# A change to a kernel

A Trainium2 kernel in raw Bass. Each change is traced through the code before it is run; then its result is given, and at the end why.

## The inputs

From the reference program:

~~~python
kernel_name = 'mk_gnn_ffn_d1_gnn_r32_de2da1'
~~~

The reference program's inputs, by name, type and shape:

~~~text
x: float32 [3125, 256]
src: int32 [53125]
dst: int32 [53125]
L0_gnn_W_proj1: float32 [256, 256]
L0_gnn_b_proj1: float32 [256]
L0_gnn_W_l1: float32 [256, 256]
L0_gnn_b_l1: float32 [256]
L0_gnn_W_r1: float32 [256, 256]
L0_gnn_W_proj2: float32 [256, 256]
L0_gnn_b_proj2: float32 [256]
L0_gnn_W_l2: float32 [256, 256]
L0_gnn_b_l2: float32 [256]
L0_gnn_W_r2: float32 [256, 256]
L0_ffn_W_fx: float32 [256, 512]
L0_ffn_b_fx: float32 [512]
L0_ffn_W_x: float32 [256, 512]
L0_ffn_b_x: float32 [512]
L0_ffn_W_slice: float32 [64, 64]
L0_ffn_b_slice: float32 [64]
L0_ffn_W_q: float32 [64, 64]
L0_ffn_W_k: float32 [64, 64]
L0_ffn_W_v: float32 [64, 64]
L0_ffn_W_out: float32 [512, 256]
L0_ffn_b_out: float32 [256]
L0_ffn_temperature: float32 [1, 8, 1, 1]
~~~

## The kernel

This version passes the check below. Parts that the changes do not touch are left out, as marked.

~~~python
from contextlib import ExitStack
import concourse.bass as bass
from concourse import mybir
ALU = mybir.AluOpType
ACT = mybir.ActivationFunctionType
AX_X = mybir.AxisListType.X
F32 = mybir.dt.float32
F16 = mybir.dt.float16
I32 = mybir.dt.int32
U32 = mybir.dt.uint32
P = 128
C = 256
KC = C // P
class Chain:
# ... lines 15 to 20 left out
    def loop(self, passes, per):
        self.done = passes * per
        self.start, self.per = self.n, per
    def end(self, passes):
        assert self.n == self.start + self.per, (self.n - self.start, self.per)
        self.n, self.done = self.start + passes * self.per, 0
def kernel_body(nc, x, src, dst, Wp1, bp1, Wl1, bl1, Wr1, Wp2, bp2, Wl2, bl2, Wr2,
                        W_fx, b_fx, W_xT, b_xT, W_slice, b_slice, W_q, W_k, W_v, W_out, b_out,
                        temperature, out):
    N = x.shape[0]
    E = src.shape[0]
    TN = 125
    T = N // TN
    D5 = 5
    Q = N // D5
# ... lines 36 to 38 left out
    KEYS = T * D5
    CT = 4
    CN = CT * TN
    CH = T // CT
    H, G = temperature.shape[1], W_slice.shape[1]
    D = W_slice.shape[0]
# ... lines 45 to 47 left out
    assert T * TN == N and Q * D5 == N and ROW * TN == E and CH * CT + 1 == T and TN == 5 * T
    assert C == 2 * P and H * G == 4 * P and D == 64 and G == 64
    SUB = 4
    GC = CN // D5 // SUB
    GROUPS = CH * GC + TN // D5 // SUB + 1
    assert GC * SUB * D5 == CN and (GROUPS - 1) * SUB + 1 == Q and GC == T
    OH_SLOT = [q % 3 for q in range(GC - 1)] + [1]
    OH_AGE = [4, 2, 4] + [3] * (GC - 4) + [2]
# ... lines 56 to 63 stand in the diff
    RG = 5
    ROUNDS = ROW // RG
    GT = 5
    assert ROUNDS * RG == ROW and E % N == 0 and T % GT == 0
    g_sum_dram = nc.dram_tensor("g_sum_scratch", (T, TN, 2 * C), F32, kind="Internal").ap()
    g_y_dram = nc.dram_tensor("g_y_scratch", (N, 2 * C), F16, kind="Internal").ap()
# ... lines 70 to 73 left out
    xp_dram = nc.dram_tensor("xp_scratch", (N, 2 * C), F16, kind="Internal").ap()
    x1_dram = nc.dram_tensor("x1_scratch", (T, TN, C), F32, kind="Internal").ap()
    cnt_dram = nc.dram_tensor("cnt_scratch", (N,), F32, kind="Internal").ap()
# ... lines 77 to 79 left out
    with ExitStack() as ctx:
        def sb(name, shape, dt=F32):
            return ctx.enter_context(nc.sbuf_tensor(name, shape, dt))
        def sem(name):
            return ctx.enter_context(nc.semaphore(name))
        adj = sb("adj", [P, T, N + 1], F16)
        adj_words = T * (N + 1) // 2
        y = sb("y", [P, T, 2 * C], F16)
        ps = ctx.enter_context(nc.psum_tensor("ps", [P, 8, 512], F32))
# ... lines 89 to 97 left out
        key_t = sb("key_t", [P, Q + 3], F16)
        low_t = sb("low_t", [P, Q + 3], F16)
# ... lines 100 to 156 left out
        cnt = r.take([TN, T])
# ... lines 158 to 175 left out
        y_half = r.take([TN, 2, 2 * C], F16)
# ... lines 177 to 185 left out
        iota_low = r.take([P, P, 2], F16)
        iota_key = r.take([P, KEYS, 2], F16)
        oh_low = r.take([P, 3 * SUB // 2, P, 2], F16)
        oh_key = r.take([P, 3 * SUB // 2, KEYS, 2], F16)
# ... lines 190 to 210 left out
        f_ones_row = r.take([1, TN])
# ... lines 212 to 231 left out
        wo = r.take([D, H, C])
        bo = r.take([1, C])
# ... lines 234 to 248 left out
        osT = r.take([D, HG])
        t_sb = r.take([P, PAIRS, C])
        w_st = r.take([P, 2, PAIRS, TN])
# ... lines 252 to 254 left out
        consts, dve_consts = sem("consts"), sem("dve_consts")
# ... lines 256 to 259 left out
        keys_ready, turned, tables_ready = sem("keys_ready"), sem("turned"), sem("tables_ready")
        rt_row, rt_done, rt_ready, fold_done, fold_ready, fold_stored = (sem(n) for n in (
            "rt_row", "rt_done", "rt_ready", "fold_done", "fold_ready", "fold_stored"))
        cnt_out, cnt_in, rcnt_ready = sem("cnt_out"), sem("cnt_in"), sem("rcnt_ready")
        cnt_rows_ready, total_done, covered_ready = sem("cnt_rows_ready"), sem("total_done"), sem("covered_ready")
# ... lines 265 to 270 left out
        oh_ready, built, stored = sem("oh_ready"), sem("built"), sem("adj_stored")
# ... lines 272 to 296 left out
        w_st_ready, out_done, out_ready = sem("w_st_ready"), sem("out_done"), sem("out_ready")
# ... lines 298 to 300 left out
        def _(sp):
            def load_x(t, par):
                sp.dma_start(x_in[:, par, :], x_t[bass.ds(t, 1)].rearrange("a p c -> p (a c)")).then_inc(x_loaded[par], 16)
            def store_xr(n, par):
                sp.wait_ge(xr_ready[0], n + 1)
                sp.dma_start(xr_dram[bass.ds(n, 1)].rearrange("a p c -> p (a c)"), xr_o[:, par, :]).then_inc(xr_stored[0][par], 16)
            def load_layer(Wp, Wr, Wl, bp, bl, done):
# ... lines 308 to 310 left out
                sp.dma_start(bias_l[:, :], bl.rearrange("(a c) -> a c", a=1).to_broadcast([P, C])).then_inc(done, 16)
# ... lines 312 to 327 left out
            def load_and_store(i, par):
                t, m = 2 * i + 6 - par, 2 * i + 2 - par
                sp.wait_ge(xn_ready, 2 * i + 5 - par)
                load_x(t, par)
                store_xr(m, par)
            with sp.Fori(0, 2) as i:
                load_and_store(i, 1)
                load_and_store(i, 0)
# ... lines 336 to 348 stand in the diff
                if not first:
                    if k == 0:
                        sp.wait_ge(x_turned[1], n - CT + 1)
                    else:
                        sp.wait_ge(x1_stored[j], 16 * chunk)
                sp.dma_start(o_t[:, j, :], (xr_dram, xr2_dram)[k][bass.ds(n, 1)].rearrange("a p c -> p (a c)")).then_inc(xr_loaded[k][j], 16)
# ... lines 355 to 365 left out
            with sp.Fori(1, CH) as ch:
# ... lines 367 to 375 left out
            def load_res(n, j, first):
                if not first:
                    sp.wait_ge(x1_ready, n - CT + 1)
                sp.dma_start(x_res[:, j, :], x_t[bass.ds(n, 1)].rearrange("a p c -> p (a c)")).then_inc(res_loaded[j], 16)
# ... lines 380 to 394 left out
            sp.wait_ge(fold_stored, 32)
            sp.dma_start(wxs, wxs_dram).then_inc(slice_w_in, 16)
            sp.dma_start(bxs, bxs_dram).then_inc(slice_w_in, 16)
            def load_f(t, j, first):
                if not first:
                    sp.wait_ge(f_xn_ready, t - R + 1)
                sp.dma_start(f_in[:, j, :], x1_dram[bass.ds(t, 1)].rearrange("a p c -> p (a c)")).then_inc(f_loaded[j], 16)
# ... lines 402 to 408 left out
            sp.dma_start(wo, W_out.rearrange("(h d) c -> d h c", d=D)).then_inc(mid_w_in, 16)
            sp.dma_start(bo, b_out.rearrange("(a c) -> a c", a=1)).then_inc(mid_w_in, 16)
# ... lines 411 to 415 left out
            def load_out(t, par, first):
                if not first:
                    sp.wait_ge(out_ready, t - 1)
                sp.dma_start(y_in[:, par, :], x1_dram[bass.ds(t, 1)].rearrange("a p c -> p (a c)")).then_inc(out_in[par], 16)
# ... lines 420 to 426 left out
        def _(pool):
# ... lines 428 to 430 left out
            pool.iota(thr, [[T, TN]], base=0, channel_multiplier=0, **small).then_inc(consts, 1)
            pool.iota(base5, [[D5, 5]], base=0, channel_multiplier=T, **small)
            pool.iota(own, [[1, T]], base=0, channel_multiplier=T, **small).then_inc(consts, 1)
            pool.affine_select(out=ident[:, :], in_=ones, compare_op=ALU.is_equal, fill=0.0, base=0,
                               pattern=[[-1, P]], channel_multiplier=1).then_inc(consts, 1)
            pool.iota(iota_low, [[1, P], [0, 2]], base=0, channel_multiplier=0, **small)
            pool.iota(iota_key, [[1, KEYS], [0, 2]], base=1, channel_multiplier=0, **small)
            pool.memset(key_t[:, Q:Q + 3], 0.0)
            pool.memset(eps, EPS_LN)
            pool.memset(low_t[:, Q:Q + 3], 0.0).then_inc(consts, 1)
            pool.wait_ge(r0_ready, 1)
            pool.indirect_dma_start(picked, None, dst.rearrange("(p k) -> p k", k=ROW),
                                    bass.IndirectOffsetOnAxis(ap=r0_i.bitcast(U32), axis=0)).then_inc(row_in, 16)
            dst_1, src_1 = dst.rearrange("(e a) -> e a", a=1), src.rearrange("(e a) -> e a", a=1)
            pool.wait_ge(start_ready, 1)
            pool.indirect_dma_start(coarse, None, dst_1,
                                    bass.IndirectOffsetOnAxis(ap=start_i.bitcast(U32), axis=0)).then_inc(coarse_in, 16)
            pool.wait_ge(fine_ready, 1)
            for i in range(5):
                at = bass.IndirectOffsetOnAxis(ap=start5_i[:, i, 0:1].bitcast(U32), axis=0)
# ... lines 451 to 459 left out
            pool.wait_ge(covered_ready, 1)
            is_covered = pool.value_load(covered[0:1, 0:1], min_val=0, max_val=1)
            with pool.If(is_covered == 1):
# ... lines 463 to 468 stand in the diff
                general_tables(0)
                pool.dma_start(g_y_dram.rearrange("(t p) c -> p t c", p=TN), y[0:TN, :, :]).then_inc(g_y_out, 16)
                pool.iota(g_node, [[TN, T]], base=0, channel_multiplier=1, **small).then_inc(g_node_ready, 1)
                pieces = dst.rearrange("(s n) -> s n", n=N)
                pool.dma_start(g_all_i, pieces[0:1].to_broadcast([TN, N])).then_inc(g_all_in, 16)
                with pool.Fori(1, E // N) as s_:
                    pool.wait_ge(g_all_used, s_)
                    pool.dma_start(g_all_i, pieces[bass.ds(s_, 1)].to_broadcast([TN, N])).then_inc(g_all_in, 16)
                pool.wait_ge(g_y_out, 16)
            pool.nop()
            def general_gathers(k):
                table = g_y_dram if k == 0 else xp_dram
                def sweep(s_):
                    chunk = (T // GT) * k + s_
                    def group(i, slot):
                        u = ROW * chunk + RG * i + slot
                        pool.wait_ge(g_free, u + 2)
                        pool.wait_ge(g_idx_ready, u + 2 * k + 2)
                        pool.tensor_copy(g_idx[:, (slot + 1) % RG, 0:1], g_src[:, bass.ds(RG * i + slot + 1, 1)]
                                         ).then_inc(g_idx_ready, 1)
                        pool.indirect_dma_start(g_rows[:, slot, :], None, table,
                                                bass.IndirectOffsetOnAxis(ap=g_idx[:, slot, 0:1].bitcast(U32), axis=0)
                                                ).then_inc(g_in[slot], 16)
                    with pool.Fori(0, ROUNDS) as i:
                        for slot in range(RG):
                            group(i, slot)
                    pool.wait_ge(g_sum_ready, chunk + 1)
                    pool.dma_start(g_sum_dram[bass.ds(GT * s_, GT)].rearrange("t p c -> p t c"), g_sum).then_inc(g_sum_out, 16)
                with pool.If(is_covered == 1):
                    pool.nop()
                with pool.Else():
                    if k:
                        pool.wait_ge(stored, GROUPS)
# ... lines 502 to 518 left out
            def store_2(n, par, half=True):
                pool.wait_ge(lo_ready[1], n + 1)
                pool.dma_start(xp_t[bass.ds(n, 1)].rearrange("a p c -> p (a c)"),
                               y_half[:, par, :] if half else y[0:TN, LAST, :]).then_inc(y_half_stored[par], 16)
                pool.wait_ge(xr_ready[1], n + 1)
                pool.dma_start(xr2_dram[bass.ds(n, 1)].rearrange("a p c -> p (a c)"), xr_o[:, par, :]).then_inc(xr_stored[1][par], 16)
# ... lines 525 to 536 left out
            def store_x1(n, j):
                pool.wait_ge(stats2_ready, n + 1)
                pool.dma_start(x1_dram[bass.ds(n, 1)].rearrange("a p c -> p (a c)"), o_t[:, j, :]).then_inc(x1_stored[j], 16)
# ... lines 540 to 554 left out
            def quotient(t, j, first):
# ... lines 556 to 558 left out
                pool.tensor_tensor(f_w[:, j, :].rearrange("p (h g) -> p h g", h=H), f_e[:, j, :].rearrange("p (h g) -> p h g", h=H),
                                   f_rs[:, j, :].unsqueeze(2).to_broadcast([TN, H, G]), ALU.mult).then_inc(fw_ready, 1)
# ... lines 561 to 566 left out
            def store_out(t, par):
                pool.wait_ge(out_ready, t + 1)
                pool.dma_start(out_t[bass.ds(t, 1)].rearrange("a p c -> p (a c)"), y_o[:, par, :]).then_inc(out_stored[par], 16)
# ... lines 570 to 576 left out
        def _(pe):
# ... lines 578 to 584 left out
            def project(k, n, par):
                pe.wait_ge(hT_ready[k], n + 1)
                if not isinstance(n, int) or n >= 1:
# ... lines 588 to 593 left out
                if not isinstance(n, int) or n >= 1:
# ... lines 595 to 598 left out
            def times_wl(k, n, par):
                pe.wait_ge(xpT_ready[k], n + 1)
                if not isinstance(n, int) or n >= 1:
# ... lines 602 to 605 left out
            def front(n, par):
                if not isinstance(n, int) or n < T:
                    turn(0, n, xn[:, par, :])
                if not isinstance(n, int) or n >= 2:
# ... lines 610 to 615 stand in the diff
            front(0, 0)
            pe.wait_ge(weights_in, 16 * 5)
            for n in range(1, 5):
                front(n, n % 2)
            pe.wait_ge(fold_in, 16 * 5)
            for kc in range(KC):
                for h in range(H):
                    last = pe.matmul(ps[:, kc, h * G:(h + 1) * G], wxT[:, h, kc * P:(kc + 1) * P], wsl, start=True, stop=True)
            for h in range(H):
                last = pe.matmul(ps[0:1, 2, h * G:(h + 1) * G], bxT[:, h:h + 1], wsl, start=True, stop=True)
# ... lines 626 to 629 left out
            for n in range(5, 8):
                front(n, n % 2)
            pe.wait_ge(fold_ready, 2)
            for i in range(5):
                pe.wait_ge(keys_ready, i + 1)
                if i >= 3:
                    pe.wait_ge(tables_ready, 2 * (i - 2))
# ... lines 637 to 665 stand in the diff
                    pe.wait_ge(sq_done[k], n - 1)
                if k == 0 and not general:
                    pe.wait_ge(stored, GC * ch + -(-T * (j + 1) // SUB) if not isinstance(n, int) or n < LAST else GROUPS)
                if general:
                    pe.wait_ge(g_sum_in[j], 16 * (ch + 1 + k * (CH + (j == 0))))
                    pe.matmul(ps[0:TN, j % 2, :], ident[0:TN, 0:TN], g_ring[0:TN, j, :], start=True, stop=True).then_inc(agg_done[k], 1)
                for t in range(T):
                    if not general:
                        if k == 1 and isinstance(n, int) and n == 0:
# ... lines 675 to 677 left out
                                pe.wait_ge(y_in2[t // 8], 16)
                        last = pe.matmul(ps[0:TN, j % 2, :], adj[0:TN, t, bass.ds(TN * n, TN)], y[0:TN, t, :],
                                         start=(t == 0), stop=(t == LAST))
                        if t == LAST:
# ... lines 682 to 689 stand in the diff
                            s = T * j + t
                            if s % SUB == 0 and s // SUB < groups:
                                count(GC * ch + LEAD + s // SUB, LEAD + s // SUB)
                            if nexts and t == TURN_AT:
                                turn(1, CT * (ch - 1) + j, o_t[:, j, :])
                            if nexts and t == PROJECT_AT:
                                project(1, CT * (ch - 1) + j, j % 2)
                            if nexts and t == WL_AT:
                                times_wl(1, CT * (ch - 1) + j, j % 2)
                        sum_tile(0, ch, j, general, steps)
                chunk(0, GC, False)
                pe.wait_ge(w2_in, 16 * 5)
                chunk(1, GC, True)
                with pe.Fori(2, CH - 1) as ch:
                    chunk(ch, GC, True)
                chunk(CH - 1, GROUPS - GC * (CH - 1) - LEAD, True)
# ... lines 706 to 730 left out
            def general_sweeps(k):
                def sweep(s_):
                    chunk = (T // GT) * k + s_
                    def group(i, slot, first=False, final=False):
                        pe.wait_ge(g_in[slot], 16 * (ROUNDS * chunk + i + 1))
                        pe.wait_ge(g_oh_ready, ROW * chunk + RG * i + slot + 1)
# ... lines 737 to 776 left out
            def logits(t, j):
# ... lines 778 to 780 left out
                to = ps[0:TN, 4 if j % 2 == 0 else 7, :]
                for kc in range(KC):
                    pe.matmul(to, f_xT[:, j, kc, :], wxs[:, kc, :], start=(kc == 0), stop=False)
                pe.matmul(to, f_ones_row, bxs, start=False, stop=True).then_inc(lg_done, 1)
# ... lines 785 to 832 left out
            for h in range(H):
                hs = slice(h * G, (h + 1) * G)
                last = pe.matmul(ps[0:G, 6, h * D:(h + 1) * D], tokT[:, hs], wv, start=True, stop=True)
# ... lines 836 to 838 left out
            for h in range(H):
                hs = slice(h * G, (h + 1) * G)
                last = pe.matmul(ps[0:G, 7, hs], qT[:, hs], kT[:, hs], start=True, stop=True)
            last.then_inc(mid_pe, 1)
            pe.wait_ge(mid_dve, 6)
            for h in range(H):
                last = pe.transpose(ps[0:G, 4, h * G:(h + 1) * G], a_w[:, h, :], ident[0:G, 0:G])
# ... lines 846 to 848 left out
            for h in range(H):
                last = pe.matmul(ps[0:D, 5, h * G:(h + 1) * G], v_sb[:, h * D:(h + 1) * D], aT[:, h * G:(h + 1) * G],
                                 start=True, stop=True)
            last.then_inc(mid_pe, 1)
            pe.wait_ge(mid_dve, 8)
# ... lines 854 to 860 stand in the diff
                if not first:
# ... lines 862 to 869 stand in the diff
            outputs(2, 0, False)
            with pe.Fori(0, (T - 3) // 2) as i:
                outputs(2 * i + 3, 1, False)
                outputs(2 * i + 4, 0, False)
        @block.scalar
        def _(act):
# ... lines 876 to 878 left out
            def turned_x(k, n, par):
                act.wait_ge(x_turned[k], n + 1)
                if not isinstance(n, int) or n >= 2:
                    act.wait_ge(xr_done[k], n - 1)
                act.activation(hT[:, par].rearrange("p k n -> p (k n)"), ps[:, 4, 0:KC * TN], ACT.Copy).then_inc(hT_ready[k], 1)
            def projected(k, n, par):
                act.wait_ge(xpT_done[k], n + 1)
                if not isinstance(n, int) or n >= 2:
# ... lines 887 to 890 left out
            def high(k, n, to):
                act.wait_ge(y_done[k], n + 1)
                act.activation(to, ps[0:TN, 6, 0:C], ACT.Copy).then_inc(hi_ready[k], 1)
            def table(i, at, to):
                act.wait_ge(turned, i + 1)
                act.activation(to[:, 0:Q].rearrange("e (p i) -> e i p", i=5)[:, i, :], ps[:, i % 3, at:at + TN],
                               ACT.Copy).then_inc(tables_ready, 1)
            def front(n, par):
                if not isinstance(n, int) or n < T:
                    turned_x(0, n, par)
                if not isinstance(n, int) or n >= 2:
                    high(0, n - 2, y[0:TN, bass.ds(n - 2, 1), 0:C].rearrange("p a c -> p (a c)"))
                if not isinstance(n, int) or n + 2 < T:
# ... lines 904 to 909 stand in the diff
            std_of(1, 1)
            for n in range(8):
                front(n, n % 2)
            for i in range(5):
# ... lines 914 to 933 stand in the diff
            def norms(k, ch, tiles):
                act.wait_ge(sq_done[k], CT * ch + tiles)
                act.activation(nrm[:, 0:tiles], ss[:, 0:tiles], ACT.Sqrt).then_inc(nrm_ready[k], 1)
            def half_high(n, par, stores):
# ... lines 938 to 958 stand in the diff
                            turned_x(1, CT * (ch - 1) + j, j % 2)
                        if nexts and t == PROJECT_AT:
                            projected(1, CT * (ch - 1) + j, j % 2)
                        if nexts and t == WL_AT:
                            half_high(CT * (ch - 1) + j, j % 2, 2 * (ch - 1) + j // 2)
            chunk(0, GC, False)
            act.wait_ge(xr_done[0], T)
            act.wait_ge(w2_in, 16 * 5)
            chunk(1, GC, True)
            with act.Fori(2, CH - 1) as ch:
                chunk(ch, GC, True)
            chunk(CH - 1, GROUPS - GC * (CH - 1) - LEAD, True)
# ... lines 971 to 1003 left out
            def f_turned(t, j):
# ... lines 1005 to 1007 left out
                act.activation(f_xT[:, j].rearrange("p k n -> p (k n)"), ps[:, 5, 0:KC * TN], ACT.Copy).then_inc(f_xT_ready, 1)
# ... lines 1009 to 1011 left out
            def w_turned(t):
                act.wait_ge(wT_done, t + 1)
                act.activation(w_tr[:, :, bass.ds(TN * t, TN)], ps[:, 6, 0:PAIRS * TN].rearrange("p (k n) -> p k n", k=PAIRS),
                               ACT.Copy).then_inc(wT_ready, 1)
# ... lines 1016 to 1032 left out
            act.activation(sT[:, 0, :], ps[:, 4, :], ACT.Copy).then_inc(mid_act, 1)
            act.wait_ge(mid_pe, 3)
            act.activation(qT, ps[0:D, 4, :], ACT.Copy).then_inc(mid_act, 1)
            act.wait_ge(mid_pe, 5)
            act.activation(v_sb, ps[0:G, 6, :], ACT.Copy).then_inc(mid_act, 1)
# ... lines 1038 to 1040 left out
        def _(dve):
            c = Chain(dve, dve_steps)
            def later(n, m):
                return not isinstance(n, int) or n >= m
# ... lines 1045 to 1053 left out
            def norm_x(n, par):
                dve.wait_ge(std_ready, n + 1)
                if later(n, 1):
                    dve.wait_ge(xn_ready, n)
                c.link(dve.reciprocal(rstd, std[:, par:par + 1]))
                if later(n, 2):
                    dve.wait_ge(x_turned[0], n - 1)
                dve.tensor_scalar(xn[:, par, :], x_in[:, par, :], mv[:, par, 0:1], rstd, ALU.subtract, ALU.mult).then_inc(xn_ready, 1)
            def low(k, n, half):
                dve.wait_ge(hi_ready[k], n + 1)
                dve.tensor_tensor(half[:, C:2 * C], ps[0:TN, 6, 0:C], half[:, 0:C], ALU.subtract).then_inc(lo_ready[k], 1)
            def add_bias(k, n, par, stores):
                dve.wait_ge(xr_done[k], n + 1)
                if later(n, 2):
                    dve.wait_ge(xr_stored[k][par], 16 * stores)
                dve.tensor_tensor(xr_o[:, par, :], ps[0:TN, 7, 0:C], bias_l[0:TN, :], ALU.add).then_inc(xr_ready[k], 1)
            def front(n, par, loads):
                if not isinstance(n, int) or n + 1 < T:
                    norm_x(n + 1, 1 - par)
                if not isinstance(n, int) or n + 2 < T:
                    row_stats_x(n + 2, par, loads)
                if later(n, 2):
                    low(0, n - 2, y[0:TN, bass.ds(n - 2, 1), :].rearrange("p a c -> p (a c)"))
                if not isinstance(n, int) or n + 2 < T:
# ... lines 1078 to 1083 stand in the diff
            dve.tensor_scalar(step, thr, rowmax, None, ALU.is_gt).then_inc(step_ready, 1)
            row_stats_x(0, 0, 1)
            row_moments(0, 0)
            dve.wait_ge(r0_done, 1)
# ... lines 1088 to 1093 left out
            front(0, 0, 2)
            front(1, 1, 2)
# ... lines 1096 to 1101 left out
            front(2, 0, 3)
            front(3, 1, 3)
# ... lines 1104 to 1106 left out
            dve.tensor_copy(rtemp_row, rtemp.unsqueeze(2).to_broadcast([1, H, G])).then_inc(rt_row, 1)
# ... lines 1108 to 1114 left out
            front(4, 0, 4)
            front(5, 1, 4)
            dve.wait_ge(fold_done, 1)
            dve.wait_ge(rt_done, 1)
            dve.tensor_copy(rtemp_all, ps[:, 3, :]).then_inc(rt_ready, 1)
            dve.wait_ge(rt_ready, 1)
# ... lines 1121 to 1123 left out
            c.link(dve.tensor_tensor(bxs_t, ps[0:1, 2, :].rearrange("p (h g) -> p h g", h=H),
                                     bsl.unsqueeze(1).to_broadcast([1, H, G]), ALU.add))
            dve.tensor_tensor(bxs_o, bxs_t, rtemp_row, ALU.mult).then_inc(fold_ready, 1)
            front(6, 0, 5)
            for i in range(5):
# ... lines 1129 to 1135 left out
                c.link(dve.scalar_tensor_tensor(out=valid[:, i], in0=dl[:, i], scalar=float(D5), in1=ge0[:, i],
                                                op0=ALU.is_lt, op1=ALU.mult))
                c.link(dve.scalar_tensor_tensor(out=pair_f[:, i], in0=hi_i[:, i], scalar=float(D5), in1=dl[:, i],
                                                op0=ALU.mult, op1=ALU.add))
# ... lines 1140 to 1161 stand in the diff
            dve.wait_ge(rcnt_ready, 1)
            is_covered = dve.value_load(covered[0:1, 0:1], min_val=0, max_val=1)
            def general_one_hots(k):
                def sweep(s_):
                    chunk, rel = (T // GT) * k + s_, (T // GT + 1) * k + s_
                    def group(i, slot):
                        kk = RG * i + slot
                        dve.wait_ge(g_rel_ready, rel + 1)
                        dve.wait_ge(g_free, ROW * chunk + kk + 1)
                        dve.tensor_scalar(g_oh[:, slot, :], g_iota, g_rel[:, bass.ds(kk, 1)], None, ALU.is_equal).then_inc(g_oh_ready, 1)
                    with dve.Fori(0, ROUNDS) as i:
                        for slot in range(RG):
                            group(i, slot)
# ... lines 1175 to 1177 left out
                    if not isinstance(chunk, int) or chunk > 0:
                        dve.wait_ge(g_sum_out, 16 * chunk)
                    dve.tensor_copy(g_sum, ps[0:TN, 0:GT, :]).then_inc(g_sum_ready, 1)
                if k:
                    dve.wait_ge(g_rel_ready, T // GT + 1)
                    dve.wait_ge(stored, GROUPS)
# ... lines 1184 to 1189 left out
                with dve.Fori(1, T // GT) as s_:
# ... lines 1191 to 1193 left out
            with dve.Else():
# ... lines 1195 to 1199 left out
                with dve.Fori(0, E // N) as s_:
                    g.loop(s_, T + 1)
# ... lines 1202 to 1204 left out
                    for t in range(T):
                        g.link(dve.tensor_scalar(g_eq, g_all, g_node[:, t:t + 1], None, ALU.is_equal, ALU.add,
                                                 accum_out=g_part[:, t:t + 1]))
                    g.link(dve.tensor_tensor(g_cnt, g_cnt, g_part, ALU.add))
                g.end(E // N)
                g.link(dve.tensor_scalar(g_cnt, g_cnt, 1.0, None, ALU.max))
                g.link(dve.reciprocal(rcnt[0:TN, :], g_cnt))
# ... lines 1212 to 1228 stand in the diff
                for half in range(KC):
                    last = dve.scalar_tensor_tensor(out=o_t[:, j, :], in0=ps[0:TN, j % 2, half * C:(half + 1) * C],
                                                    scalar=rcnt[0:TN, bass.ds(n, 1)], in1=o_t[:, j, :],
# ... lines 1232 to 1248 left out
                if k == 1:
                    row_stats(ch, tiles - 1)
            def row_stats(ch, j):
# ... lines 1252 to 1277 stand in the diff
            dve.wait_ge(w2_in, 16 * 5)
            chunk(1, GC, True)
            with dve.Fori(2, CH - 1) as ch:
                c.loop(ch - 2, CT + 2)
                chunk(ch, GC, True)
# ... lines 1283 to 1288 stand in the diff
                if 2 <= p:
                    low(1, n - 2, y_half[:, p % 2, :])
                if p <= CT:
                    add_bias(1, n - 1, (p - 1) % 2, (n - 1) // 2)
# ... lines 1293 to 1295 left out
            add_bias(1, LAST, 0, LAST // 2)
            low(1, LAST, y[0:TN, LAST, :])
# ... lines 1298 to 1310 left out
            with dve.Fori(1, CH) as ch:
                c.loop(ch - 1, CT + 2)
                chunk_2(ch)
            c.end(CH - 1)
# ... lines 1315 to 1330 left out
            def normed(t, j, first, loads):
# ... lines 1332 to 1334 left out
                dve.tensor_scalar(f_xn[:, j, 0:C], f_in[:, j, :], mean2[:, bass.ds(t, 1)],
                                  rstd2[:, bass.ds(t, 1)], ALU.subtract, ALU.mult).then_inc(f_xn_ready, 1)
            def softmax(t, j, first):
                bank = ps[0:TN, 4 if j % 2 == 0 else 7, :].rearrange("p (h g) -> p h g", h=H)
# ... lines 1339 to 1343 left out
                dve.tensor_tensor(e, bank, f_mx[:, j, :].unsqueeze(2).to_broadcast([TN, H, G]), ALU.subtract).then_inc(sub_ready, 1)
# ... lines 1345 to 1382 left out
            dve.tensor_tensor(a_e, sc, am.unsqueeze(2).to_broadcast([G, H, G]), ALU.subtract).then_inc(mid_dve, 1)
# ... lines 1384 to 1386 left out
            dve.tensor_tensor(a_w, a_e, a_r.unsqueeze(2).to_broadcast([G, H, G]), ALU.mult).then_inc(mid_dve, 1)
            dve.wait_ge(mid_pe, 7)
            dve.tensor_copy(aT, ps[0:G, 4, :]).then_inc(mid_dve, 1)
            dve.wait_ge(mid_pe, 8)
            dve.tensor_copy(osT, ps[0:D, 5, :]).then_inc(mid_dve, 1)
            dve.wait_ge(mid_pe, 9)
            for b in range(2):
                dve.tensor_copy(t_sb[:, 2 * b:2 * b + 2, :].rearrange("p k c -> p (k c)"), ps[:, 6 + b, :]).then_inc(mid_dve, 1)
            def stage(t, par, first):
                if not first:
                    dve.wait_ge(out_done, t - 1)
                dve.tensor_copy(w_st[:, par], w_tr[:, :, bass.ds(TN * t, TN)]).then_inc(w_st_ready, 1)
            def finish(t, par, stores, loads):
                dve.wait_ge(out_done, t + 1)
# ... lines 1401 to 1441 left out
~~~

## The check

Each version is built for the chip and then run in the instruction-level simulator with its race detector on. The run must end, and the outputs must be finite and agree with the reference within bounds. A version can fail by a data race, a semaphore race, a deadlock, NaN or inf, wrong values, a read of memory that it has not written, or a refusal by the build. The simulator fills memory that was never written with NaN and refuses most reads of bytes that still belong to an earlier tile.

## Change 1, to the kernel above

~~~diff
--- before.py
+++ after.py
@@ -56,8 +56,10 @@
     BANK = [2 + q % 2 for q in range(GC)]
     BANK_AGE = [1, 3] + [2] * (GC - 2)
     LEAD = 10
-    TURN_AT, PROJECT_AT, WL_AT = 8, 14, 20
+    TURN_AT, PROJECT_AT, WL_AT = 14, 18, 23
     LAST_AT = [8, 12, 16, 21]
+    EARLY = T - 6
+    EARLY_GROUPS = {n: [g for g in range(LEAD) if g * (T + 2 - EARLY) // LEAD == n - EARLY] for n in range(EARLY, T + 2)}
     HG = H * G
     PAIRS = HG // P
     R = 4
@@ -336,13 +338,16 @@
             sp.wait_ge(fold_ready, 2)
             sp.dma_start(wxs_dram, wxs_o).then_inc(fold_stored, 16)
             sp.dma_start(bxs_dram, bxs_o.rearrange("a h g -> a (h g)")).then_inc(fold_stored, 16)
-            with sp.Fori(2, (T - 5) // 2) as i:
+            with sp.Fori(2, 5) as i:
+                load_and_store(i, 1)
+                load_and_store(i, 0)
+            sp.wait_ge(cnt_rows_ready, 1)
+            sp.dma_start(cnt_dram.rearrange("(p c) -> p c", c=T), cnt).then_inc(cnt_out, 16)
+            with sp.Fori(5, (T - 5) // 2) as i:
                 load_and_store(i, 1)
                 load_and_store(i, 0)
             for m in range(T - 4, T):
                 store_xr(m, m % 2)
-            sp.wait_ge(cnt_rows_ready, 1)
-            sp.dma_start(cnt_dram.rearrange("(p c) -> p c", c=T), cnt).then_inc(cnt_out, 16)
             sp.wait_ge(cnt_out, 16)
             sp.dma_start(rcnt[0:TN, :], cnt_dram.rearrange("(t p) -> p t", p=TN), allow_slow_non_contiguous=True).then_inc(cnt_in, 16)
             def load_xr(k, n, j, first, chunk=0):
@@ -463,6 +468,7 @@
                 pool.nop()
             with pool.Else():
                 pool.wait_ge(lo_ready[0], T)
+                pool.wait_ge(stored, LEAD)
                 pool.wait_ge(cnt_out, 16)
                 pool.wait_ge(fold_stored, 32)
                 pool.wait_ge(total_done, 1)
@@ -610,6 +616,16 @@
                     times_wl(0, n - 2, par)
                 if not isinstance(n, int) or 1 <= n <= T:
                     project(0, n - 1, 1 - par)
+            def count(g, q):
+                q %= GC
+                bank, slot = BANK[q], OH_SLOT[q]
+                pe.wait_ge(oh_ready, g + 1)
+                if not isinstance(g, int) or g >= BANK_AGE[q]:
+                    pe.wait_ge(stored, g - BANK_AGE[q] + 1)
+                for a in range(SUB):
+                    last = pe.matmul(ps[:, bank, a * KEYS:(a + 1) * KEYS], oh_low[:, slot * 2 + a // 2, :, a % 2],
+                                     oh_key[:, slot * 2 + a // 2, :, a % 2], start=True, stop=True)
+                last.then_inc(built, 1)
             pe.wait_ge(consts, 3)
             pe.wait_ge(step_ready, 1)
             pe.matmul(ps[0:TN, 3, 0:1], step, ones[0:TN, 0:1], start=True, stop=True).then_inc(r0_done, 1)
@@ -637,29 +653,21 @@
                 pe.transpose(ps[:, i % 3, 0:TN], key_f[:, i, :], ident[0:TN, 0:TN])
                 pe.transpose(ps[:, i % 3, P:P + TN], low_f[:, i, :], ident[0:TN, 0:TN]).then_inc(turned, 1)
                 front(8 + i, i % 2)
-            with pe.Fori(0, (T - 13) // 2) as i:
+            with pe.Fori(0, (EARLY - 13) // 2) as i:
                 front(2 * i + 13, 1)
                 front(2 * i + 14, 0)
-            for n in range(T, T + 2):
-                front(n, n % 2)
             pe.wait_ge(rt_ready, 1)
             pe.wait_ge(cnt_rows_ready, 1)
             pe.matmul(ps[0:1, 3, 0:1], cnt_row, ones[0:TN, 0:1], start=True, stop=True).then_inc(total_done, 1)
             pe.wait_ge(covered_ready, 1)
             pe.wait_ge(tables_ready, 10)
+            for n in range(EARLY, T + 2):
+                front(n, n % 2)
+                for g in EARLY_GROUPS[n]:
+                    count(g, g)
             pe.wait_ge(lo_ready[0], T)
             pe.wait_ge(xr_ready[0], T)
             is_covered = pe.value_load(covered[0:1, 0:1], min_val=0, max_val=1)
-            def count(g, q):
-                q %= GC
-                bank, slot = BANK[q], OH_SLOT[q]
-                pe.wait_ge(oh_ready, g + 1)
-                if not isinstance(g, int) or g >= BANK_AGE[q]:
-                    pe.wait_ge(stored, g - BANK_AGE[q] + 1)
-                for a in range(SUB):
-                    last = pe.matmul(ps[:, bank, a * KEYS:(a + 1) * KEYS], oh_low[:, slot * 2 + a // 2, :, a % 2],
-                                     oh_key[:, slot * 2 + a // 2, :, a % 2], start=True, stop=True)
-                last.then_inc(built, 1)
             def sum_tile(k, ch, j, general, steps):
                 n = CT * ch + j
                 if not isinstance(n, int) or n >= 2:
@@ -682,8 +690,6 @@
                             last.then_inc(agg_done[k], 1)
                     steps(t)
             def layer_1(general):
-                for g in range(LEAD):
-                    count(g, g)
                 def chunk(ch, groups, nexts):
                     for j in range(CT):
                         def steps(t):
@@ -854,7 +860,9 @@
             for h in range(H):
                 k = h // 2
                 to = ps[(h % 2) * G:(h % 2 + 1) * G, 6 + k // 2, (k % 2) * C:(k % 2 + 1) * C]
-                last = pe.matmul(to, osT[:, h * G:(h + 1) * G], wo[:, h, :], start=True, stop=True)
+                last = pe.matmul(to, osT[:, h * G:(h + 1) * G], wo[:, h, :], start=True, stop=h > 0)
+                if h == 0:
+                    pe.matmul(to, f_ones_row[:, 0:G], bo, start=False, stop=True)
             last.then_inc(mid_pe, 1)
             def outputs(t, par, first):
                 pe.wait_ge(w_st_ready, t + 1)
@@ -862,8 +870,8 @@
                     pe.wait_ge(out_ready, t - 1)
                 to = ps[0:TN, par, 0:C]
                 for k in range(PAIRS):
-                    pe.matmul(to, w_st[:, par, k, :], t_sb[:, k, :], start=(k == 0), stop=False)
-                pe.matmul(to, f_ones_row, bo, start=False, stop=True).then_inc(out_done, 1)
+                    last = pe.matmul(to, w_st[:, par, k, :], t_sb[:, k, :], start=(k == 0), stop=(k == PAIRS - 1))
+                last.then_inc(out_done, 1)
             pe.wait_ge(mid_dve, 10)
             outputs(0, 0, True)
             outputs(1, 1, True)
@@ -904,6 +912,15 @@
                     std_of(n + 2, par)
                 if not isinstance(n, int) or 1 <= n <= T:
                     projected(0, n - 1, 1 - par)
+            def store_counts(g, q):
+                act.wait_ge(built, g + 1)
+                if isinstance(g, int) and g == GROUPS - 1:
+                    act.activation(adj[:, :, N - D5:N], ps[:, BANK[q % GC], 0:KEYS].rearrange("p (s d) -> p s d", s=T),
+                                   ACT.Copy).then_inc(stored, 1)
+                    return
+                act.activation(adj[:, :, bass.ds(g * SUB * D5, SUB * D5)].rearrange("p s (q d) -> p q s d", q=SUB),
+                               ps[:, BANK[q % GC], 0:SUB * KEYS].rearrange("p (q s d) -> p q s d", q=SUB, s=T),
+                               ACT.Copy).then_inc(stored, 1)
             act.wait_ge(consts, 4)
             act.wait_ge(weights_in, 16 * 5)
             std_of(0, 0)
@@ -914,20 +931,17 @@
                 table(i, 0, key_t)
                 table(i, P, low_t)
                 front(8 + i, i % 2)
-            with act.Fori(0, (T - 15) // 2) as i:
+            with act.Fori(0, (EARLY - 13) // 2) as i:
                 front(2 * i + 13, 1)
                 front(2 * i + 14, 0)
-            for n in range(T - 2, T + 2):
+            act.wait_ge(cnt_out, 16)
+            act.wait_ge(fold_stored, 32)
+            act.wait_ge(total_done, 1)
+            act.wait_ge(rt_ready, 1)
+            for n in range(EARLY, T + 2):
                 front(n, n % 2)
-            def store_counts(g, q):
-                act.wait_ge(built, g + 1)
-                if isinstance(g, int) and g == GROUPS - 1:
-                    act.activation(adj[:, :, N - D5:N], ps[:, BANK[q % GC], 0:KEYS].rearrange("p (s d) -> p s d", s=T),
-                                   ACT.Copy).then_inc(stored, 1)
-                    return
-                act.activation(adj[:, :, bass.ds(g * SUB * D5, SUB * D5)].rearrange("p s (q d) -> p q s d", q=SUB),
-                               ps[:, BANK[q % GC], 0:SUB * KEYS].rearrange("p (q s d) -> p q s d", q=SUB, s=T),
-                               ACT.Copy).then_inc(stored, 1)
+                for g in EARLY_GROUPS[n]:
+                    store_counts(g, g)
             def squares(k, n, j):
                 act.wait_ge(o_ready[k], n + 1)
                 act.activation(ps[0:TN, j % 2, 0:C], o_t[:, j, :], ACT.Square, accum_out=ss[:, j:j + 1]).then_inc(sq_done[k], 1)
@@ -938,21 +952,15 @@
                 if not isinstance(n, int) or n >= 2:
                     act.wait_ge(y_half_stored[par], 16 * stores)
                 high(1, n, y_half[:, par, 0:C])
-            act.wait_ge(cnt_out, 16)
-            act.wait_ge(fold_stored, 32)
-            act.wait_ge(total_done, 1)
-            act.wait_ge(rt_ready, 1)
-            for g in range(LEAD):
-                store_counts(g, g)
             def chunk(ch, groups, nexts):
                 for j in range(CT):
                     for t in range(T):
                         s = T * j + t
                         if s % SUB == 0 and s // SUB < groups:
                             store_counts(GC * ch + LEAD + s // SUB, LEAD + s // SUB)
-                        if t == 3 and j > 0:
+                        if t == 7 and j > 0:
                             squares(0, CT * ch + j - 1, j - 1)
-                        if t == 3 and j == 0 and nexts:
+                        if t == 7 and j == 0 and nexts:
                             squares(0, CT * ch - 1, CT - 1)
                             norms(0, ch - 1, CT)
                         if nexts and t == TURN_AT:
@@ -1078,6 +1086,17 @@
                     row_moments(n + 2, par)
                 if not isinstance(n, int) or 1 <= n <= T:
                     add_bias(0, n - 1, 1 - par, loads - 3 + par)
+            def one_hots(g, q):
+                q %= GC
+                if later(g, OH_AGE[q]):
+                    dve.wait_ge(built, g - OH_AGE[q] + 1)
+                pairs = slice(OH_SLOT[q] * 2, OH_SLOT[q] * 2 + 2)
+                tile0 = g * SUB
+                to = [P, 2, P, 2], [P, 2, KEYS, 2]
+                one = [tab[:, bass.ds(tile0, SUB)].rearrange("p (a k) -> p a k", k=2).unsqueeze(2).to_broadcast(shape)
+                       for tab, shape in zip((low_t, key_t), to)]
+                dve.tensor_tensor(oh_low[:, pairs], iota_low.unsqueeze(1).to_broadcast(to[0]), one[0], ALU.is_equal)
+                dve.tensor_tensor(oh_key[:, pairs], iota_key.unsqueeze(1).to_broadcast(to[1]), one[1], ALU.is_equal).then_inc(oh_ready, 1)
             dve.wait_ge(consts, 2)
             dve.wait_ge(rows_in, 16)
             c.link(dve.tensor_copy(rowmax, rows[:, ROW - 1:ROW]))
@@ -1140,22 +1159,25 @@
                 dve.scalar_tensor_tensor(out=key_f[:, i], in0=pair_f[:, i], scalar=1.0, in1=valid[:, i],
                                          op0=ALU.add, op1=ALU.mult).then_inc(keys_ready, 1)
                 front(7 + i, (7 + i) % 2, (7 + i + 2) // 2 + 1)
-            front(12, 0, 8)
-            with dve.Fori(0, (T - 15) // 2) as i:
-                c.loop(i, 4)
-                front(2 * i + 13, 1, i + 8)
-                front(2 * i + 14, 0, i + 9)
-            c.end((T - 15) // 2)
-            for n in range(T - 2, T + 2):
-                front(n, n % 2, (n + 2) // 2 + 1)
-            for i in range(5):
                 for d in range(D5):
                     col = D5 * i + d
                     c.link(dve.tensor_scalar(junk2, win_f[:, i], own[:, col:col + 1], None, ALU.is_equal, ALU.add,
                                              accum_out=cnt[:, col:col + 1]))
             dve.tensor_reduce(cnt_row, cnt, AX_X, ALU.add).then_inc(cnt_rows_ready, 1)
+            front(12, 0, 8)
+            with dve.Fori(0, (EARLY - 13) // 2) as i:
+                c.loop(i, 4)
+                front(2 * i + 13, 1, i + 8)
+                front(2 * i + 14, 0, i + 9)
+            c.end((EARLY - 13) // 2)
             dve.wait_ge(total_done, 1)
             dve.tensor_scalar(covered[0:1, 0:1], ps[0:1, 3, 0:1], float(E), None, ALU.is_equal).then_inc(covered_ready, 1)
+            dve.wait_ge(consts, 4)
+            dve.wait_ge(tables_ready, 10)
+            for n in range(EARLY, T + 2):
+                front(n, n % 2, (n + 2) // 2 + 1)
+                for g in EARLY_GROUPS[n]:
+                    one_hots(g, g)
             dve.wait_ge(cnt_in, 16)
             c.link(dve.tensor_scalar(rcnt[0:TN, :], rcnt[0:TN, :], 1.0, None, ALU.max))
             dve.reciprocal(rcnt[0:TN, :], rcnt[0:TN, :]).then_inc(rcnt_ready, 1)
@@ -1212,17 +1234,6 @@
                 dve.wait_ge(g_iota_ready, 1)
                 general_one_hots(0)
             dve.nop()
-            def one_hots(g, q):
-                q %= GC
-                if later(g, OH_AGE[q]):
-                    dve.wait_ge(built, g - OH_AGE[q] + 1)
-                pairs = slice(OH_SLOT[q] * 2, OH_SLOT[q] * 2 + 2)
-                tile0 = g * SUB
-                to = [P, 2, P, 2], [P, 2, KEYS, 2]
-                one = [tab[:, bass.ds(tile0, SUB)].rearrange("p (a k) -> p a k", k=2).unsqueeze(2).to_broadcast(shape)
-                       for tab, shape in zip((low_t, key_t), to)]
-                dve.tensor_tensor(oh_low[:, pairs], iota_low.unsqueeze(1).to_broadcast(to[0]), one[0], ALU.is_equal)
-                dve.tensor_tensor(oh_key[:, pairs], iota_key.unsqueeze(1).to_broadcast(to[1]), one[1], ALU.is_equal).then_inc(oh_ready, 1)
             def combine(k, ch, j, n):
                 dve.wait_ge(agg_done[k], n + 1)
                 dve.wait_ge(xr_loaded[k][j], 16 * (ch + 1))
@@ -1252,26 +1263,23 @@
                 dve.wait_ge(x1_ready, CT * ch + j + 1)
                 dve.bn_stats(stats2[0:TN, bass.ds(CT * ch + j, 1), :].rearrange("p a b -> p (a b)"),
                              o_t[:, j, :]).then_inc(stats2_ready, 1)
-            dve.wait_ge(consts, 4)
-            dve.wait_ge(tables_ready, 10)
-            for g in range(LEAD):
-                one_hots(g, g)
             def chunk(ch, groups, nexts):
                 for j in range(CT):
                     for t in range(T):
                         s = T * j + t
                         if s % SUB == 0 and s // SUB < groups:
                             one_hots(GC * ch + LEAD + s // SUB, LEAD + s // SUB)
-                        if t == 1 and j > 0:
+                        before = CT * (ch - 1) + j - 1
+                        if nexts and t == 3 and (j > 0 or later(ch, 2)):
+                            add_bias(1, before, (j - 1) % 2, 2 * (ch - 1) + (j - 1) // 2)
+                        if nexts and t == 9 and (j > 0 or later(ch, 2)):
+                            low(1, before, y_half[:, (j - 1) % 2, :])
+                        if t == 11 and j > 0:
                             combine(0, ch, j - 1, CT * ch + j - 1)
-                        if t == 1 and j == 0 and nexts:
+                        if t == 11 and j == 0 and nexts:
                             combine(0, ch - 1, CT - 1, CT * ch - 1)
-                        if t == 5 and j == 0 and nexts:
+                        if t == 17 and j == 0 and nexts:
                             finish(0, ch - 1, CT)
-                        if nexts and t == PROJECT_AT + 3:
-                            add_bias(1, CT * (ch - 1) + j, j % 2, 2 * (ch - 1) + j // 2)
-                        if nexts and t == WL_AT + 3:
-                            low(1, CT * (ch - 1) + j, y_half[:, j % 2, :])
             chunk(0, GC, False)
             dve.wait_ge(xr_stored[0][0], 16 * (T // 2 + 1))
             dve.wait_ge(xr_stored[0][1], 16 * (T // 2))
@@ -1283,6 +1291,8 @@
             c.end(CH - 3)
             chunk(CH - 1, GROUPS - GC * (CH - 1) - LEAD, True)
             combine(0, CH - 1, CT - 1, CT * CH - 1)
+            add_bias(1, CT * (CH - 1) - 1, 1, CT * (CH - 1) // 2 - 1)
+            low(1, CT * (CH - 1) - 1, y_half[:, 1, :])
             finish(0, CH - 1, CT)
             for p in range(1, CT + 2):
                 n = CT * (CH - 1) + p
~~~

### Trace

1. The hunks, in order.
 - Constants: `TURN_AT, PROJECT_AT, WL_AT` become 14, 18, 23; `EARLY` and `EARLY_GROUPS` are new.
 - SP: the `cnt` store moves between two pieces of the x loop.
 - Pool, general branch: a wait on `stored`.
 - PE: `count` is defined earlier, and ten counts (banks 2 and 3) are interleaved with the last fronts.
 - PE tail: `bo` moves from `outputs` into the head 0 product (bank 6).
 - ACT: `store_counts` (writes `adj`) moves into the last fronts; squares go from t=3 to t=7.
 - DVE: `cnt` work, `covered` and ten `one_hots` move earlier; add_bias, low, combine and finish move within the chunk.

2. Numbers. `TN == 5 * T` gives T=25, N=3125, Q=625, KEYS=125, CH=6, GC=25, GROUPS=157. EARLY=19, and g*8//10 for g=0..9 is 0,0,1,2,3,4,4,5,6,7. So n=19 has groups 0,1; 20..22 have 2,3,4; 23 has 5,6; 24..26 have 7,8,9. All ten appear once, ascending. The three engines use the same table.

3. SP. i=4 loads x 13 and 14 and stores xr 9 and 10; `store_xr(10)` waits `xr_ready` 11. DVE's front(11) does add_bias(10), so 11 is reached before `cnt_rows_ready`. Front(12) needs x tile 14, loaded before SP's new wait. The second loop, i=5..9, ends at t=24. No tile is lost and no cycle forms.

4. DVE counts. The 25 `cnt` links now come between front(11) and front(12). `own` is covered by `dve.wait_ge(consts, 2)`. `c.loop(i, 4)` still spans two fronts, and `c.end((EARLY - 13) // 2)` matches its three trips. Loads: n=12 gives 8, n=13 gives 8, n=19 gives 19+2=21, 21//2+1=11; each equals `(n + 2) // 2 + 1`. Closed.

5. Could `total_done` and `covered_ready` lock? PE reaches the total matmul after front(18). DVE waits for it after its own front(18), whose inputs are PE fronts up to 18. ACT waits `total_done` after front(18). PE then waits `covered_ready`, which needs only DVE. `cnt_out` needs SP after step 3. `fold_stored` was issued before i=2. No cycle.

6. Bank 3 takes the total at `ps[0:1, 3, 0:1]`, read by DVE before `covered_ready`; count(1) comes after PE's wait for it. The `rtemp_all` read of bank 3 is covered by `rt_ready`. Bank 2 was used by the fold and by tables i=2; `fold_ready` 2 and `tables_ready` 10 precede count(0). Printed front evacuations use banks 4, 6 and 7; the lines of `project` are left out, but the old layer 1 loop already mixed project with count.

7. Early interlock. At n=19 DVE does front(19), then one_hots 0 and 1 with no `built` wait (ages 4 and 2). PE does front(19), then counts 0 and 1. ACT stores them. Count(2) waits `stored` 1. At n=23 one_hots(6) waits `built` 4, count(6) waits `stored` 5, and group 4 was stored after ACT's front(22), with group 5 next. DVE's front(20) needs std 21 and turn 19, both from fronts 19. At n=26 count(9) waits `stored` 8, met by group 7. No cycle.

8. Does an early store to `adj` overwrite something still used? ACT waits `cnt_out`, `fold_stored`, `total_done` and `rt_ready` before any. Formerly the PE waits on `lo_ready[0]` T and `xr_ready[0]` T also preceded every count; those no longer cover groups 0..9. This matters only if `x_in`, `xn` or another front buffer overlies `adj`. The allocation lines are left out. `covered` was already read by Pool unordered with the stores in the passing code, so a race-free kernel cannot have it there. `hT` and `xr_o` also live in layer 1 while `adj` is filled. The point stays open for `x_in` and `xn`; no printed line shows an overlap.

9. General branch: Pool's `wait_ge(stored, LEAD)` depends on ACT's early stores, which depend on nothing Pool does later. No lock.

10. Chunk order, j=0, nexts. PE's turn at t=14 needs DVE's finish at t=17. Before that DVE does one_hots for s=16, group 25ch+14, age 3, so group 25ch+11 must be built. PE has built up to 25ch+13 (s=12), so it is met. Finish needs norms on ACT at t=7, after squares, which wait for combine at DVE t=11. Combine needs the preceding sum tile and the `xr_loaded` of its slot, and one_hots for s=8 need group 25ch+9, already built. ACT has stored groups +10 and +11, and PE's count +13 needs just +11. Closed.

11. Sum waits. j=1 needs 25ch+13 stored: group +12 is s=8, just after ACT's t=7 squares. j=2 needs group +18, s=32, j=1 t=7, stored before squares. j=3 needs group +24, s=56. The next chunk's j=0 needs s=84, j=3 t=9. All lie before the waiting tile on ACT.

12. Late add_bias and low. `before` = 4(ch-1)+j-1. For j=0 the store count is 2(ch-1)-1 and parity 1, for j=1 2(ch-1) and parity 0, for j=3 2(ch-1)+1: each equals before//2. ch=1 skips j=0; ch=2 j=0 handles tile 3; ch=5 ends at tile 18; the added tail does 19 with count 9 and parity 1; the p loop starts at 20. Project(m) at PE t=18 follows add_bias(m-1) at DVE t=3; times_wl(m) at t=23 follows low(m-1) at t=9. The moved calls show no `c.link`, and four combines and one finish remain per pass, so `CT + 2` still fits.

13. `o_t` reuse: SP reloads slot j-1 after turn at PE tile j-1, t=14. Combine of that slot is at tile j, t=11. Slot 3 is combined in the next chunk. Ordered by `x_turned[1]` and `xr_loaded`.

14. Output bias. f_w is `f_e` times `f_rs`, the softmax over g within each head, so weights of head 0 sum to 1; adding `bo` to all 64 rows of head 0 adds `bo` once. The shape [1,64] by [1,256] into `ps[0:64, 6, 0:256]` is legal. It has `start=False` directly after head 0's start, before head 2 clears bits in that bank and those quadrants, as the Trainium skill's PSUM page describes. That clear drops bits, not finished data. The wait that covers `bo` is left out, but `outputs(0, 0, True)` used `bo` with only `w_st_ready` and `mid_dve` waits printed after this point, so it most likely lies earlier and covers the `wo` loads as well. `last` in `outputs` is the closing pair, so `out_done` marks the full sum.

15. Weighing. Every counter, bank and index closes. The riskiest access is the early ACT write to `adj` beside running fronts, closed for the printed early buffers by `act.wait_ge(total_done, 1)` and its three neighbours, and unprovable for `x_in` and `xn`. If it fails, the first failure would be a data race there. The forecast is a pass.

Verdict before the run: it passes the check (chance of passing: 71 in 100).

### Result

The version passed the check.

## Why change 1 passed

A near version deadlocked:

~~~text
DeadlockException: Deadlock detected!
simulate(): machine quiescent with 23 timeline(s) still parked — deadlock:
  core 0 I-10130: parked on SemWait { wait: SyncWait { sync_type: semaphore, id: 175, ant_name: Some("xr_ready0"), wait_mode: sem_ge_reg, wait_value: None, wait_reg: Some("SP_tmp_156") }, receive_overhead_ns: 0 }
  core 0 I-10164: parked on SemWait { wait: SyncWait { sync_type: semaphore, id: 182, ant_name: Some("lo_ready1"), wait_mode: sem_ge_reg, wait_value: None, wait_reg: Some("Pool_tmp_686") }, receive_overhead_ns: 8 }
[cut]
~~~

From that version to this one:

~~~diff
--- before.py
+++ after.py
@@ -339,11 +339,14 @@
             sp.dma_start(wxs_dram, wxs_o).then_inc(fold_stored, 16)
             sp.dma_start(bxs_dram, bxs_o.rearrange("a h g -> a (h g)")).then_inc(fold_stored, 16)
-            with sp.Fori(2, (T - 5) // 2) as i:
+            with sp.Fori(2, 5) as i:
+                load_and_store(i, 1)
+                load_and_store(i, 0)
+            sp.wait_ge(cnt_rows_ready, 1)
+            sp.dma_start(cnt_dram.rearrange("(p c) -> p c", c=T), cnt).then_inc(cnt_out, 16)
+            with sp.Fori(5, (T - 5) // 2) as i:
                 load_and_store(i, 1)
                 load_and_store(i, 0)
             for m in range(T - 4, T):
                 store_xr(m, m % 2)
-            sp.wait_ge(cnt_rows_ready, 1)
-            sp.dma_start(cnt_dram.rearrange("(p c) -> p c", c=T), cnt).then_inc(cnt_out, 16)
             sp.wait_ge(cnt_out, 16)
             sp.dma_start(rcnt[0:TN, :], cnt_dram.rearrange("(t p) -> p t", p=TN), allow_slow_non_contiguous=True).then_inc(cnt_in, 16)
~~~

The riskiest new wait is ACT's `act.wait_ge(cnt_out, 16)`. It now stands after front(18) and before front(19), so the `cnt` store must not need any later front. SP issues that store after its loop `sp.Fori(2, 5)`. By then SP has stored xr tiles up to 10, needing `xr_ready` 11, which DVE's front(11) gives. `cnt_rows_ready` follows on DVE before front(12). ACT can therefore be released.

In the near version the store stood after `store_xr` for every tile. ACT would stop after front(18). PE could project tile 18, but not tile 19, whose `hT_ready` comes from ACT's front(19). DVE's front(19) calls `low(0, 17)` before `add_bias(0, 18)`, and that `low` needs `hi_ready` 18 from ACT's front(19). `xr_ready` therefore stays at 18, while SP's store of tile 18 needs 19. SP waited for ACT, and ACT for SP's later `cnt` store. The message shows `xr_ready0` under a register wait on SP, which fits a `store_xr` inside the loop. Its printed part does not show ACT's wait, so that side is likely, read from the code. Pool's wait on `lo_ready1` belongs to layer 2 and is likely a consequence. The rule comes from the code: one queue issues in order, so a store placed behind a blocked wait cannot release it.

On a chip. No chip run of this version is shown, and a pass in the simulator leaves that open.

The trace in hindsight. The forecast was right. Step 3 decided it, with xr 9 and 10 stored at i=4 and `xr_ready` 11 reached before `cnt_rows_ready`. Step 5 joined it to ACT's wait, though only in the words "cnt_out needs SP after step 3". One sentence of step 4 is false: the 25 `cnt` links do not all stand between front(11) and front(12). The `for d` loop now sits inside the `for i` loop, so five links follow each of fronts 7 to 11, and only the last five and the reduce come between front(11) and front(12). The verdict does not depend on it, since `cnt_rows_ready` still follows front(11).

Step 15 named the early `adj` write as the riskiest access and did not name the moved `cnt` store. Step 8 rested on left-out allocation lines for `x_in` and `xn`, and step 14 on a left-out wait for `bo`. The clean run settles both for the simulator: no race and no wrong value there. The branch for uncovered inputs, step 9, stays a reading of the code unless the test inputs take it.

To carry over. When a wait on a DMA moves ahead of part of a pipelined loop, find where the issuing queue issues that DMA, and check that every wait ahead of it is met by work done before the moved wait.
